# A change to a kernel

A Trainium2 kernel in raw Bass. Each change is traced through the code before it is run; then its result is given, and at the end why.

## The kernel

This version passes the check below.

~~~python
import concourse.bass as bass
from concourse import mybir
from contextlib import ExitStack
F32 = mybir.dt.float32
BF16 = mybir.dt.bfloat16
F16 = mybir.dt.float16
I32 = mybir.dt.int32
ACT = mybir.ActivationFunctionType
ALU = mybir.AluOpType
P = 128
TABLES = 26
VECS = TABLES + 1
SLOTS = 32
SHIFTS = (VECS - 1) // 2
PAIRS = VECS * SHIFTS
VECS_PER_CHUNK = 9
CHUNKS = VECS // VECS_PER_CHUNK
CHUNK = VECS_PER_CHUNK * SHIFTS
QUADS = P // 4
PER_FILL = 4
FILLS = QUADS // PER_FILL
PICKED = [0, 7, 15, 16]
ROWS = 1000
PARTS = 8
ROWS_PER_PART = ROWS // PARTS
SPLIT = 3
GATHERED = [f for f in range(TABLES) if f not in PICKED]
DENSE = len(GATHERED)
ORDER = [*GATHERED, TABLES, *PICKED]
GROUP = 4
GROUPS = [list(range(g, min(g + GROUP, DENSE + 1))) for g in range(0, DENSE + 1, GROUP)]
NG = len(GROUPS)
NP = len(PICKED)
EARLY = 2
TURN_GAPS = (NG + 1) // 2
GAPS = TURN_GAPS + 4
GRAM_GAP, PAIRS_GAP, L1_GAP, L2_GAP = range(TURN_GAPS, GAPS)
PICKS = NP * PARTS * SPLIT
PICK_SHARES = [5] * (TURN_GAPS - 1) + [6, 18, 4, 4]
PICK_SHARES.append(PICKS // 2 - sum(PICK_SHARES))
PICK_AT = [sum((PICK_SHARES * 2)[:k]) for k in range(2 * GAPS + 1)]
def picks_complete(s, *gaps):
    per_table = PARTS * SPLIT
    return [k for g in gaps for k in range(NP)
            if PICK_AT[s * GAPS + g] < (k + 1) * per_table <= PICK_AT[s * GAPS + g + 1]]
SPLIT_ORDER = [(k, a) for k0 in range(0, NP, 2) for a in range(SPLIT) for k in range(k0, min(k0 + 2, NP))]
TAKEN_ORDER = [(k, a) for k, a in SPLIT_ORDER if a < SPLIT - 1]
def pair_rows():
    rows = []
    for v in range(VECS):
        for k in range(1, SHIFTS + 1):
            a, b = sorted((ORDER[v], ORDER[(v + k) % VECS]))
            if b == TABLES:
                rows.append(P + a)
            else:
                rows.append(P + TABLES + a * TABLES - a * (a + 1) // 2 + b - a - 1)
    return rows
def dlrm_tower(nc, dense, ids, picked_ids, tables, w1_pairs, w1_dense, b1, w2, b2, w3, eye, row_of, out):
    B = dense.shape[0]
    TILES = B // P
    ROUNDS = TILES // 2
    WIDE = 2 * P
    H1, H2 = w2.shape
    M1, M2 = H1 // P, H2 // P
    dense_v = dense.rearrange("(p t) d -> p t d", t=TILES)
    ids_v = ids.rearrange("(p t) f -> p t f", t=TILES)
    out_v = out.rearrange("b o -> o b")
    ctx = ExitStack()
    with ctx:
        def sb(name, shape, dt=F32):
            return ctx.enter_context(nc.sbuf_tensor(name, shape, dt))
        def pb(name, shape):
            return ctx.enter_context(nc.psum_tensor(name, shape, F32))
        def sem(name):
            return ctx.enter_context(nc.semaphore(name))
        ident = sb("ident", [P, P])
        rowid = sb("rowid", [ROWS_PER_PART, PARTS])
        w1p = sb("w1p", [CHUNK, CHUNKS, H1])
        w1d2 = sb("w1d2", [P, 2, H1])
        w1d = sb("w1d", [P, H1])
        w2s = sb("w2s", [P, M1, H2])
        w3s = sb("w3s", [P, M2])
        b1s = sb("b1s", [P, M1])
        b2s = sb("b2s", [P, M2])
        idx = [sb(f"idx{s}", [P, TABLES], I32) for s in range(2)]
        rows = [sb(f"rows{s}", [P, DENSE + 1, P]) for s in range(2)]
        vecs = [sb(f"vecs{s}", [P, P, SLOTS]) for s in range(2)]
        blocks = sb("blocks", [P, QUADS, VECS])
        dots = sb("dots", [P, VECS + SHIFTS, SLOTS])
        packed = sb("packed", [P, PAIRS])
        pairs = sb("pairs", [CHUNK, CHUNKS, P])
        h1 = sb("h1", [P, M1, P])
        h2 = sb("h2", [P, M2, P])
        y = sb("y", [1, P, TILES])
        idb = sb("idb", [ROWS_PER_PART, NP, WIDE], I32)
        idh = sb("idh", [ROWS_PER_PART, NP, WIDE], F16)
        onehot = [sb(f"onehot{k}", [ROWS_PER_PART, PARTS, WIDE], BF16) for k in range(NP)]
        parts = [sb(f"parts{k}", [ROWS_PER_PART, PARTS, SPLIT, P], BF16) for k in range(NP)]
        picks = sb("picks", [P, NP, WIDE])
        left = [onehot[k][:, :, :].bitcast(F32) for k in range(NP)]
        shifted = dots[:, :, :].rearrange("p a b -> p (a b)")
        shifted = bass.AP(tensor=shifted.tensor, offset=shifted.offset + SLOTS,
                          ap=[list(shifted.ap[0]), [SLOTS + 1, VECS], [SLOTS, SHIFTS]])
        turned = [pb(f"turned{b}", [P, GROUP, P]) for b in range(2)]
        gram = [pb(f"gram{b}", [P, 512]) for b in range(2)]
        picked = [pb(f"picked{b}", [P, 512]) for b in range(2)]
        small = pb("small", [P, 512])
        pre1 = pb("pre1", [P, M1, P])
        pairs_ps = small[0:CHUNK, 0:CHUNKS * P].rearrange("p (c s) -> p c s", c=CHUNKS)
        pre2 = small[:, 0:M2 * P].rearrange("p (m s) -> p m s", m=M2)
        y_ps = small[0:1, CHUNKS * P:(CHUNKS + 1) * P]
        eye_landed = sem("eye_landed")
        rowid_landed = sem("rowid_landed")
        weights_landed = sem("weights_landed")
        table_landed = [sem(f"table_landed{k}") for k in range(NP)]
        part_split = sem("part_split")
        part_taken = sem("part_taken")
        early_ids_landed = sem("early_ids_landed")
        late_ids_landed = sem("late_ids_landed")
        ids_cast = sem("ids_cast")
        onehot_ready = [sem(f"onehot_ready{k}") for k in range(NP)]
        picked_full = [sem(f"picked_full{b}") for b in range(2)]
        picked_kept = [sem(f"picked_kept{b}") for b in range(2)]
        placed = sem("placed")
        idx_landed = [sem(f"idx_landed{s}") for s in range(2)]
        dense_landed = [sem(f"dense_landed{s}") for s in range(2)]
        rows_landed = [[sem(f"rows_landed{s}_{g}") for g in range(NG)] for s in range(2)]
        rows_used = [sem(f"rows_used{s}") for s in range(2)]
        gathers_begun = sem("gathers_begun")
        w1d_summed = sem("w1d_summed")
        pads_zeroed = sem("pads_zeroed")
        turned_full = [sem(f"turned_full{b}") for b in range(2)]
        turned_kept = [sem(f"turned_kept{b}") for b in range(2)]
        gram_full = [sem(f"gram_full{b}") for b in range(2)]
        gram_kept = [sem(f"gram_kept{b}") for b in range(2)]
        dots_ready = sem("dots_ready")
        packed_ready = sem("packed_ready")
        pairs_full = sem("pairs_full")
        pairs_kept = sem("pairs_kept")
        pre1_full = sem("pre1_full")
        h1_ready = sem("h1_ready")
        pre2_full = sem("pre2_full")
        h2_ready = sem("h2_ready")
        y_full = sem("y_full")
        y_kept = sem("y_kept")
        stored = sem("stored")
        WEIGHT_DMAS = 6
        PICK_USES = [(NP + 1) // 2, NP // 2]
        LATE = NP - EARLY
        def load_picked_ids(eng, first, last, r, landed):
            src = picked_ids[first:last, r, :]
            src = bass.AP(tensor=src.tensor, offset=src.offset, ap=[[0, ROWS_PER_PART]] + [list(a) for a in src.ap])
            eng.dma_start(idb[:, first:last, :], src).then_inc(landed, 16)
        block = ctx.enter_context(nc.Block())
        @block.sync
        def _(sp):
            def load_tile(i, s):
                sp.wait_ge(rows_used[s], i + 1)
                sp.dma_start(idx[s][:, :], ids_v[:, i * 2 + s, :]).then_inc(idx_landed[s], 16)
                sp.dma_start(rows[s][:, DENSE, :], dense_v[:, i * 2 + s, :]).then_inc(dense_landed[s], 16)
            def load_table(k):
                src = tables[PICKED[k]].rearrange("(p c) d -> p c d", c=PARTS)
                sp.dma_start(left[k], src).then_inc(table_landed[k], 16)
            def round_(i, builds_early):
                sp.wait_ge(onehot_ready[NP - 1], i + 1)
                load_picked_ids(sp, EARLY, NP, i + 1, late_ids_landed)
                load_tile(i + 1, 0)
                load_tile(i + 1, 1)
                if builds_early:
                    sp.wait_ge(onehot_ready[EARLY - 1], i + 2)
                    load_picked_ids(sp, 0, EARLY, i + 2, early_ids_landed)
            load_table(0)
            load_tile(0, 0)
            for k in range(1, NP):
                load_table(k)
            sp.dma_start(rowid[:, :], row_of).then_inc(rowid_landed, 16)
            load_picked_ids(sp, 0, EARLY, 0, early_ids_landed)
            load_picked_ids(sp, EARLY, NP, 0, late_ids_landed)
            sp.dma_start(ident[:, :], eye).then_inc(eye_landed, 16)
            load_tile(0, 1)
            sp.dma_start(w1d2[:, :, :], w1_dense.rearrange("(a p) n -> p a n", a=2)).then_inc(weights_landed, 16)
            sp.dma_start(w1p[:, :, :], w1_pairs.rearrange("(c p) n -> p c n", c=CHUNKS)).then_inc(weights_landed, 16)
            sp.dma_start(w2s[:, :, :], w2.rearrange("(c p) n -> p c n", p=P)).then_inc(weights_landed, 16)
            with nc.allow_non_contiguous_dma(reason="a few hundred words, once"):
                sp.dma_start(b1s[:, :], b1.rearrange("(c p) -> p c", p=P)).then_inc(weights_landed, 16)
                sp.dma_start(b2s[:, :], b2.rearrange("(c p) -> p c", p=P)).then_inc(weights_landed, 16)
                sp.dma_start(w3s[:, :], w3.rearrange("(c p) o -> p (c o)", p=P)).then_inc(weights_landed, 16)
            sp.wait_ge(onehot_ready[EARLY - 1], 1)
            load_picked_ids(sp, 0, EARLY, 1, early_ids_landed)
            with sp.Fori(0, ROUNDS - 2) as i:
                round_(i, True)
            round_(ROUNDS - 2, False)
            sp.wait_ge(y_kept, 1 + TILES)
            sp.dma_start(out_v, y[:, :, :].rearrange("o p t -> o (p t)")).then_inc(stored, 16)
            sp.wait_ge(stored, 16)
        @block.gpsimd
        def _(pool):
            for free in (*rows_used, *turned_kept, *gram_kept, *picked_kept, dots_ready, y_kept):
                pool.sem_inc(free, 1)
            with pool.Fori(0, ROUNDS) as i:
                for s in range(2):
                    pool.wait_ge(idx_landed[s], (i + 1) * 16)
                    pool.sem_inc(gathers_begun, 1)
                    for g, group in enumerate(GROUPS):
                        for v in group:
                            if v != DENSE:
                                f = ORDER[v]
                                pool.indirect_dma_start(
                                    rows[s][:, v, :], None, tables[f],
                                    bass.IndirectOffsetOnAxis(ap=idx[s][:, f:f + 1], axis=0),
                                ).then_inc(rows_landed[s][g], 16)
        def keep_turned(eng, copy, i, s, bank):
            for g, group in enumerate(GROUPS):
                r = s * NG + g
                if r % 2 == bank:
                    eng.wait_ge(turned_full[bank], i * NG + (r // 2 + 1))
                    dst = vecs[s][:, :, group[0]:group[-1] + 1].rearrange("p (q j) v -> p v j q", j=4)
                    src = turned[bank][:, 0:len(group), :].rearrange("p v (j q) -> p v j q", j=4)
                    copy(dst, src).then_inc(turned_kept[bank], 1)
        def keep_gram(eng, copy, i, s, quadrants):
            for n in range(FILLS):
                eng.wait_ge(gram_full[n % 2], i * FILLS + (s * FILLS // 2 + n // 2 + 1))
                if n == 0:
                    eng.wait_ge(dots_ready, i * 2 + (1 + s))
                for j in quadrants:
                    src = gram[n % 2][32 * j:32 * j + 32, 0:PER_FILL * 4 * VECS]
                    src = src.rearrange("p (q j v) -> p q j v", j=4, v=VECS)[:, :, j, :]
                    last = copy(blocks[32 * j:32 * j + 32, n * PER_FILL:(n + 1) * PER_FILL, :], src)
                last.then_inc(gram_kept[n % 2], 1)
        @block.scalar
        def _(act):
            for k, a in SPLIT_ORDER:
                if a == 0:
                    act.wait_ge(table_landed[k], 16)
                else:
                    act.wait_ge(part_taken, TAKEN_ORDER.index((k, a - 1)) + 1)
                nc.scalar.copy(parts[k][:, :, a, :], left[k]).then_inc(part_split, 1)
            def keep_picked(k, n):
                b = k % 2
                act.wait_ge(picked_full[b], n * PICK_USES[b] + (k // 2 + 1))
                if not (isinstance(n, int) and n == 0):
                    act.wait_ge(placed, n * 2)
                nc.scalar.copy(picks[:, k, :], picked[b][:, 0:WIDE]).then_inc(picked_kept[b], 1)
            def round_(i, picks_next):
                def place(s):
                    dst = vecs[s][:, :, DENSE + 1:VECS].rearrange("p (q j) v -> p v j q", j=4)
                    src = picks[:, :, s * P:(s + 1) * P].rearrange("p v (j q) -> p v j q", j=4)
                    nc.scalar.copy(dst, src).then_inc(placed, 1)
                for s in range(2):
                    keep_turned(act, nc.scalar.copy, i, s, 1)
                    if s == 0:
                        for b in range(2):
                            act.wait_ge(picked_kept[b], i * PICK_USES[b] + (1 + PICK_USES[b]))
                        place(0)
                    if picks_next:
                        for k in picks_complete(s, *range(TURN_GAPS)):
                            keep_picked(k, i + 1)
                    keep_gram(act, nc.scalar.copy, i, s, (0, 1))
                    if s == 0:
                        place(1)
                    if picks_next:
                        for k in picks_complete(s, GRAM_GAP):
                            keep_picked(k, i + 1)
                    act.wait_ge(dots_ready, i * 2 + (1 + s + 1))
                    nc.scalar.copy(packed[:, :].rearrange("p (v k) -> p v k", k=SHIFTS),
                                   shifted).then_inc(packed_ready, 1)
                    act.wait_ge(pairs_full, i * 2 + (s + 1))
                    nc.scalar.copy(pairs[:, :, :], pairs_ps).then_inc(pairs_kept, 1)
                    act.wait_ge(pre1_full, i * 2 + (s + 1))
                    for m in range(M1):
                        nc.scalar.activation(h1[:, m, :], pre1[:, m, :], ACT.Relu,
                                             bias=b1s[:, m:m + 1]).then_inc(h1_ready, 1)
                    if picks_next:
                        for k in picks_complete(s, PAIRS_GAP, L1_GAP):
                            keep_picked(k, i + 1)
                    act.wait_ge(pre2_full, i * 2 + (s + 1))
                    for m in range(M2):
                        nc.scalar.activation(h2[:, m, :], pre2[:, m, :], ACT.Relu,
                                             bias=b2s[:, m:m + 1]).then_inc(h2_ready, 1)
                    if picks_next:
                        for k in picks_complete(s, L2_GAP):
                            keep_picked(k, i + 1)
                    act.wait_ge(y_full, i * 2 + (s + 1))
                    nc.scalar.copy(y[:, :, bass.ds(i * 2 + s, 1)],
                                   y_ps.rearrange("o (p t) -> o p t", t=1)).then_inc(y_kept, 1)
            for k in range(NP):
                keep_picked(k, 0)
            act.wait_ge(weights_landed, 16 * WEIGHT_DMAS)
            with act.Fori(0, ROUNDS - 1) as i:
                round_(i, True)
            round_(ROUNDS - 1, False)
        @block.vector
        def _(dve):
            for s in range(2):
                nc.vector.memset(vecs[s][:, :, VECS:SLOTS], 0.0).then_inc(pads_zeroed, 1)
            def take(k, a):
                dve.wait_ge(part_split, SPLIT_ORDER.index((k, a)) + 1)
                nc.vector.tensor_tensor(left[k], left[k], parts[k][:, :, a, :],
                                        ALU.subtract).then_inc(part_taken, 1)
            def build(k, n, landed, casts):
                dve.wait_ge(landed, n * 16 + 16)
                if isinstance(n, int) and n == 0:
                    dve.wait_ge(part_split, SPLIT_ORDER.index((k, SPLIT - 1)) + 1)
                else:
                    b = k % 2
                    dve.wait_ge(picked_full[b], (n - 1) * PICK_USES[b] + (k // 2 + 1))
                nc.vector.tensor_copy(idh[:, k, :], idb[:, k, :]).then_inc(ids_cast, 1)
                dve.wait_ge(ids_cast, casts + 1)
                for c in range(PARTS):
                    last = nc.vector.tensor_scalar(onehot[k][:, c, :], idh[:, k, :], rowid[:, c:c + 1], None,
                                                   ALU.is_equal)
                last.then_inc(onehot_ready[k], 1)
            def round_(i, picks_next, builds_early):
                for s in range(2):
                    keep_turned(dve, nc.vector.tensor_copy, i, s, 0)
                    keep_gram(dve, nc.vector.tensor_copy, i, s, (2, 3))
                    for b in range(2):
                        dve.wait_ge(gram_kept[b], i * (2 * FILLS) + (1 + (s + 1) * FILLS))
                    by_vec = blocks[:, :, :].rearrange("p q v -> p v q")
                    nc.vector.transpose(dots[:, 0:VECS, :], by_vec)
                    nc.vector.transpose(dots[:, VECS:VECS + SHIFTS, :], by_vec[:, 0:SHIFTS, :]).then_inc(dots_ready, 1)
                    if s == 0 and picks_next:
                        for k in range(EARLY, NP):
                            build(k, i + 1, late_ids_landed, i * NP + (NP + EARLY + k - EARLY))
                    if s == 1 and builds_early:
                        for k in range(EARLY):
                            build(k, i + 2, early_ids_landed, i * NP + (NP + EARLY + LATE + k))
            for at, (k, a) in enumerate(TAKEN_ORDER):
                take(k, a)
                if at == 0:
                    dve.wait_ge(rowid_landed, 16)
                if a == SPLIT - 2 and k % 2 and k > 1:
                    for done in (k - 3, k - 2):
                        build(done, 0, early_ids_landed if done < EARLY else late_ids_landed, done)
            for k in range((NP - 1) // 2 * 2 - (2 if NP % 2 else 0), NP):
                build(k, 0, early_ids_landed if k < EARLY else late_ids_landed, k)
            dve.wait_ge(weights_landed, 16 * WEIGHT_DMAS)
            nc.vector.tensor_tensor(w1d[:, :], w1d2[:, 0, :], w1d2[:, 1, :], ALU.add).then_inc(w1d_summed, 1)
            for k in range(EARLY):
                build(k, 1, early_ids_landed, NP + k)
            with dve.Fori(0, ROUNDS - 2) as i:
                round_(i, True, True)
            round_(ROUNDS - 2, True, False)
            round_(ROUNDS - 1, False, False)
        @block.tensor
        def _(pe):
            def pick(n, first, last):
                for at in range(first, last):
                    k, (c, a) = at // (PARTS * SPLIT), divmod(at % (PARTS * SPLIT), SPLIT)
                    b = k % 2
                    begins, ends = at % (PARTS * SPLIT) == 0, (at + 1) % (PARTS * SPLIT) == 0
                    if begins:
                        pe.wait_ge(onehot_ready[k], n + 1)
                        pe.wait_ge(picked_kept[b], n * PICK_USES[b] + (1 + k // 2))
                    product = nc.tensor.matmul(picked[b][:, 0:WIDE], parts[k][:, c, a, :], onehot[k][:, c, :],
                                               start=begins, stop=ends)
                    if ends:
                        product.then_inc(picked_full[b], 1)
            def round_(i, picks_next):
                for s in range(2):
                    def gap(g):
                        if picks_next:
                            pick(i + 1, PICK_AT[s * GAPS + g], PICK_AT[s * GAPS + g + 1])
                    for g, group in enumerate(GROUPS):
                        r = s * NG + g
                        n = sum(v != DENSE for v in group)
                        if n:
                            pe.wait_ge(rows_landed[s][g], i * (16 * n) + 16 * n)
                        if DENSE in group:
                            pe.wait_ge(dense_landed[s], i * 16 + 16)
                        pe.wait_ge(turned_kept[r % 2], i * NG + (1 + r // 2))
                        for k, v in enumerate(group):
                            last = nc.tensor.transpose(turned[r % 2][:, k, :], rows[s][:, v, :], ident[:, :])
                        last.then_inc(turned_full[r % 2], 1)
                        if g % 2 or g == NG - 1:
                            gap(g // 2)
                    for b in range(2):
                        used = len([r for r in range((s + 1) * NG) if r % 2 == b])
                        pe.wait_ge(turned_kept[b], i * NG + (1 + used))
                    pe.wait_ge(placed, i * 2 + (s + 1))
                    four = vecs[s][:, :, :].rearrange("p (q j) v -> p q j v", j=4)
                    for n in range(FILLS):
                        pe.wait_ge(gram_kept[n % 2], i * (2 * FILLS) + (1 + s * FILLS + n // 2 * 2))
                        for k in range(PER_FILL):
                            q = n * PER_FILL + k
                            last = nc.tensor.matmul(
                                gram[n % 2][:, k * 4 * VECS:(k + 1) * 4 * VECS],
                                four[:, q, :, :].rearrange("p j v -> p (j v)"), four[:, q, :, 0:VECS],
                                start=True, stop=True)
                            if q == 0:
                                last.then_inc(rows_used[s], 1)
                        last.then_inc(gram_full[n % 2], 1)
                    gap(GRAM_GAP)
                    pe.wait_ge(packed_ready, i * 2 + (s + 1))
                    pe.wait_ge(y_kept, i * 2 + (1 + s))
                    for c in range(CHUNKS):
                        last = nc.tensor.transpose(pairs_ps[:, c, :], packed[:, c * CHUNK:(c + 1) * CHUNK], ident[:, :])
                    last.then_inc(pairs_full, 1)
                    gap(PAIRS_GAP)
                    pe.wait_ge(pairs_kept, i * 2 + (s + 1))
                    dense_t = vecs[s][:, :, DENSE].rearrange("p (q j) -> p j q", j=4)
                    for m in range(M1):
                        nc.tensor.matmul(pre1[:, m, :], w1d[:, m * P:(m + 1) * P], dense_t,
                                         start=True, stop=False)
                        for c in range(CHUNKS):
                            last = nc.tensor.matmul(pre1[:, m, :], w1p[:, c, m * P:(m + 1) * P], pairs[:, c, :],
                                                    start=False, stop=(c == CHUNKS - 1))
                    last.then_inc(pre1_full, 1)
                    gap(L1_GAP)
                    for m in range(M2):
                        for c in range(M1):
                            if m == 0:
                                pe.wait_ge(h1_ready, i * (2 * M1) + (s * M1 + c + 1))
                            last = nc.tensor.matmul(pre2[:, m, :], w2s[:, c, m * P:(m + 1) * P], h1[:, c, :],
                                                    start=(c == 0), stop=(c == M1 - 1))
                    last.then_inc(pre2_full, 1)
                    gap(L2_GAP)
                    pe.wait_ge(h2_ready, i * (2 * M2) + (s + 1) * M2)
                    for c in range(M2):
                        last = nc.tensor.matmul(y_ps, w3s[:, c:c + 1], h2[:, c, :], start=(c == 0), stop=(c == M2 - 1))
                    last.then_inc(y_full, 1)
            pick(0, 0, PICKS)
            pe.wait_ge(eye_landed, 16)
            pe.wait_ge(weights_landed, 16 * WEIGHT_DMAS)
            pe.wait_ge(w1d_summed, 1)
            pe.wait_ge(pads_zeroed, 2)
            with pe.Fori(0, ROUNDS - 1) as i:
                round_(i, True)
            round_(ROUNDS - 1, False)
def kernel(**inputs):
    import numpy as _np
    import concourse.bacc as _bacc
    from concourse import mybir as _mybir
    from concourse.bass_utils import run_bass_kernel_spmd as _run
    x = {name: _np.asarray(a) for name, a in inputs.items()}
    w1 = x["W_top1"]
    given = {"dense": x["r_dense_features"], "ids": x["ids"]}
    given |= {f"table{f}": x[f"tbl_{f}"] for f in range(TABLES)}
    rounds = x["ids"].shape[0] // (2 * P)
    given["picked_ids"] = x["ids"][:, PICKED].reshape(P, rounds, 2, NP).transpose(3, 1, 2, 0).reshape(NP, rounds, 2 * P)
    given |= {"w1_pairs": w1[_np.array(pair_rows())],
              "w1_dense": _np.concatenate([w1[:P], w1[-P:]]),
              "b1": x["b_top1"], "w2": x["W_top2"], "b2": x["b_top2"], "w3": x["W_top3"],
              "eye": _np.eye(P, dtype=_np.float32),
              "row_of": _np.arange(ROWS, dtype=_np.float32).reshape(ROWS_PER_PART, PARTS)}
    nc = _bacc.Bacc("TRN2", target_bir_lowering=False, num_devices=1)
    aps, arrays = {}, {}
    for name, a in given.items():
        a = _np.ascontiguousarray(a)
        arrays[f"in_{name}"] = a
        aps[name] = nc.dram_tensor(f"in_{name}", a.shape, _mybir.dt.from_np(a.dtype), kind="ExternalInput").ap()
    out = nc.dram_tensor("out_y", (x["ids"].shape[0], 1), _mybir.dt.float32, kind="ExternalOutput").ap()
    dlrm_tower(nc, aps["dense"], aps["ids"], aps["picked_ids"], [aps[f"table{f}"] for f in range(TABLES)], aps["w1_pairs"],
               aps["w1_dense"], aps["b1"], aps["w2"], aps["b2"], aps["w3"], aps["eye"], aps["row_of"],
               out)
    r = _run(nc, [arrays], core_ids=[0])
    return r.results[0]["out_y"]
~~~

## The check

Each version is built for the chip and then run in the instruction-level simulator with its race detector on. The run must end, and the outputs must be finite and agree with the reference within bounds. A version can fail by a data race, a semaphore race, a deadlock, NaN or inf, wrong values, a read of memory that it has not written, or a refusal by the build. The simulator fills memory that was never written with NaN and refuses most reads of bytes that still belong to an earlier tile.

## Change 1, to the kernel above

~~~diff
--- before.py
+++ after.py
@@ -32,11 +32,12 @@
 NG = len(GROUPS)
 NP = len(PICKED)
 EARLY = 2
-TURN_GAPS = (NG + 1) // 2
-GAPS = TURN_GAPS + 4
-GRAM_GAP, PAIRS_GAP, L1_GAP, L2_GAP = range(TURN_GAPS, GAPS)
+L1_GAP, TURN_GAP, PLACE_GAP, GRAM_GAP = range(4)
+GAPS = 4
+TURN_GAP_AFTER = 1
+L2_AFTER = 3
 PICKS = NP * PARTS * SPLIT
-PICK_SHARES = [5] * (TURN_GAPS - 1) + [6, 18, 4, 4]
+PICK_SHARES = [7, 6, 12]
 PICK_SHARES.append(PICKS // 2 - sum(PICK_SHARES))
 PICK_AT = [sum((PICK_SHARES * 2)[:k]) for k in range(2 * GAPS + 1)]
 def picks_complete(s, *gaps):
@@ -97,7 +98,7 @@
         onehot = [sb(f"onehot{k}", [ROWS_PER_PART, PARTS, WIDE], BF16) for k in range(NP)]
         parts = [sb(f"parts{k}", [ROWS_PER_PART, PARTS, SPLIT, P], BF16) for k in range(NP)]
         picks = sb("picks", [P, NP, WIDE])
-        left = [onehot[k][:, :, :].bitcast(F32) for k in range(NP)]
+        left = [sb(f"left{k}", [ROWS_PER_PART, PARTS, P]) for k in range(NP)]
         shifted = dots[:, :, :].rearrange("p a b -> p (a b)")
         shifted = bass.AP(tensor=shifted.tensor, offset=shifted.offset + SLOTS,
                           ap=[list(shifted.ap[0]), [SLOTS + 1, VECS], [SLOTS, SHIFTS]])
@@ -160,7 +161,7 @@
                 sp.dma_start(rows[s][:, DENSE, :], dense_v[:, i * 2 + s, :]).then_inc(dense_landed[s], 16)
             def load_table(k):
                 src = tables[PICKED[k]].rearrange("(p c) d -> p c d", c=PARTS)
-                sp.dma_start(left[k], src).then_inc(table_landed[k], 16)
+                sp.dma_start(left[k][:, :, :], src).then_inc(table_landed[k], 16)
             def round_(i, builds_early):
                 sp.wait_ge(onehot_ready[NP - 1], i + 1)
                 load_picked_ids(sp, EARLY, NP, i + 1, late_ids_landed)
@@ -169,12 +170,12 @@
                 if builds_early:
                     sp.wait_ge(onehot_ready[EARLY - 1], i + 2)
                     load_picked_ids(sp, 0, EARLY, i + 2, early_ids_landed)
+            load_tile(0, 0)
             load_table(0)
-            load_tile(0, 0)
+            sp.dma_start(rowid[:, :], row_of).then_inc(rowid_landed, 16)
+            load_picked_ids(sp, 0, EARLY, 0, early_ids_landed)
             for k in range(1, NP):
                 load_table(k)
-            sp.dma_start(rowid[:, :], row_of).then_inc(rowid_landed, 16)
-            load_picked_ids(sp, 0, EARLY, 0, early_ids_landed)
             load_picked_ids(sp, EARLY, NP, 0, late_ids_landed)
             sp.dma_start(ident[:, :], eye).then_inc(eye_landed, 16)
             load_tile(0, 1)
@@ -190,12 +191,12 @@
             with sp.Fori(0, ROUNDS - 2) as i:
                 round_(i, True)
             round_(ROUNDS - 2, False)
-            sp.wait_ge(y_kept, 1 + TILES)
+            sp.wait_ge(y_kept, TILES)
             sp.dma_start(out_v, y[:, :, :].rearrange("o p t -> o (p t)")).then_inc(stored, 16)
             sp.wait_ge(stored, 16)
         @block.gpsimd
         def _(pool):
-            for free in (*rows_used, *turned_kept, *gram_kept, *picked_kept, dots_ready, y_kept):
+            for free in (*rows_used, *turned_kept, *gram_kept, *picked_kept, dots_ready):
                 pool.sem_inc(free, 1)
             with pool.Fori(0, ROUNDS) as i:
                 for s in range(2):
@@ -234,74 +235,82 @@
                     act.wait_ge(table_landed[k], 16)
                 else:
                     act.wait_ge(part_taken, TAKEN_ORDER.index((k, a - 1)) + 1)
-                nc.scalar.copy(parts[k][:, :, a, :], left[k]).then_inc(part_split, 1)
+                nc.scalar.copy(parts[k][:, :, a, :], left[k][:, :, :]).then_inc(part_split, 1)
             def keep_picked(k, n):
                 b = k % 2
                 act.wait_ge(picked_full[b], n * PICK_USES[b] + (k // 2 + 1))
                 if not (isinstance(n, int) and n == 0):
                     act.wait_ge(placed, n * 2)
                 nc.scalar.copy(picks[:, k, :], picked[b][:, 0:WIDE]).then_inc(picked_kept[b], 1)
-            def round_(i, picks_next):
-                def place(s):
-                    dst = vecs[s][:, :, DENSE + 1:VECS].rearrange("p (q j) v -> p v j q", j=4)
-                    src = picks[:, :, s * P:(s + 1) * P].rearrange("p v (j q) -> p v j q", j=4)
-                    nc.scalar.copy(dst, src).then_inc(placed, 1)
+            def place(i, s):
+                dst = vecs[s][:, :, DENSE + 1:VECS].rearrange("p (q j) v -> p v j q", j=4)
+                src = picks[:, :, s * P:(s + 1) * P].rearrange("p v (j q) -> p v j q", j=4)
+                nc.scalar.copy(dst, src).then_inc(placed, 1)
+            def relu_h1(tiles):
+                act.wait_ge(pre1_full, tiles + 1)
+                for m in range(M1):
+                    nc.scalar.activation(h1[:, m, :], pre1[:, m, :], ACT.Relu,
+                                         bias=b1s[:, m:m + 1]).then_inc(h1_ready, 1)
+            def relu_h2(tiles):
+                act.wait_ge(pre2_full, tiles + 1)
+                for m in range(M2):
+                    nc.scalar.activation(h2[:, m, :], pre2[:, m, :], ACT.Relu,
+                                         bias=b2s[:, m:m + 1]).then_inc(h2_ready, 1)
+            def keep_y(tiles):
+                act.wait_ge(y_full, tiles + 1)
+                nc.scalar.copy(y[:, :, bass.ds(tiles, 1)],
+                               y_ps.rearrange("o (p t) -> o p t", t=1)).then_inc(y_kept, 1)
+            def round_(i, first, picks_next):
+                def keep_complete(s, *gaps):
+                    if picks_next:
+                        for k in picks_complete(s, *gaps):
+                            keep_picked(k, i + 1)
                 for s in range(2):
+                    has_last = s == 1 or not first
+                    last_tile = i * 2 + (s - 1)
+                    if has_last:
+                        relu_h1(last_tile)
                     keep_turned(act, nc.scalar.copy, i, s, 1)
+                    if has_last:
+                        relu_h2(last_tile)
+                    keep_complete(s, L1_GAP, TURN_GAP)
                     if s == 0:
                         for b in range(2):
                             act.wait_ge(picked_kept[b], i * PICK_USES[b] + (1 + PICK_USES[b]))
-                        place(0)
-                    if picks_next:
-                        for k in picks_complete(s, *range(TURN_GAPS)):
-                            keep_picked(k, i + 1)
+                        place(i, 0)
+                    keep_complete(s, PLACE_GAP)
                     keep_gram(act, nc.scalar.copy, i, s, (0, 1))
                     if s == 0:
-                        place(1)
-                    if picks_next:
-                        for k in picks_complete(s, GRAM_GAP):
-                            keep_picked(k, i + 1)
+                        place(i, 1)
+                    if has_last:
+                        keep_y(last_tile)
                     act.wait_ge(dots_ready, i * 2 + (1 + s + 1))
                     nc.scalar.copy(packed[:, :].rearrange("p (v k) -> p v k", k=SHIFTS),
                                    shifted).then_inc(packed_ready, 1)
+                    keep_complete(s, GRAM_GAP)
                     act.wait_ge(pairs_full, i * 2 + (s + 1))
                     nc.scalar.copy(pairs[:, :, :], pairs_ps).then_inc(pairs_kept, 1)
-                    act.wait_ge(pre1_full, i * 2 + (s + 1))
-                    for m in range(M1):
-                        nc.scalar.activation(h1[:, m, :], pre1[:, m, :], ACT.Relu,
-                                             bias=b1s[:, m:m + 1]).then_inc(h1_ready, 1)
-                    if picks_next:
-                        for k in picks_complete(s, PAIRS_GAP, L1_GAP):
-                            keep_picked(k, i + 1)
-                    act.wait_ge(pre2_full, i * 2 + (s + 1))
-                    for m in range(M2):
-                        nc.scalar.activation(h2[:, m, :], pre2[:, m, :], ACT.Relu,
-                                             bias=b2s[:, m:m + 1]).then_inc(h2_ready, 1)
-                    if picks_next:
-                        for k in picks_complete(s, L2_GAP):
-                            keep_picked(k, i + 1)
-                    act.wait_ge(y_full, i * 2 + (s + 1))
-                    nc.scalar.copy(y[:, :, bass.ds(i * 2 + s, 1)],
-                                   y_ps.rearrange("o (p t) -> o p t", t=1)).then_inc(y_kept, 1)
             for k in range(NP):
                 keep_picked(k, 0)
             act.wait_ge(weights_landed, 16 * WEIGHT_DMAS)
-            with act.Fori(0, ROUNDS - 1) as i:
-                round_(i, True)
-            round_(ROUNDS - 1, False)
+            round_(0, True, True)
+            with act.Fori(1, ROUNDS - 1) as i:
+                round_(i, False, True)
+            round_(ROUNDS - 1, False, False)
+            relu_h1(TILES - 1)
+            relu_h2(TILES - 1)
+            keep_y(TILES - 1)
         @block.vector
         def _(dve):
             for s in range(2):
                 nc.vector.memset(vecs[s][:, :, VECS:SLOTS], 0.0).then_inc(pads_zeroed, 1)
             def take(k, a):
                 dve.wait_ge(part_split, SPLIT_ORDER.index((k, a)) + 1)
-                nc.vector.tensor_tensor(left[k], left[k], parts[k][:, :, a, :],
+                nc.vector.tensor_tensor(left[k][:, :, :], left[k][:, :, :], parts[k][:, :, a, :],
                                         ALU.subtract).then_inc(part_taken, 1)
             def build(k, n, landed, casts):
                 dve.wait_ge(landed, n * 16 + 16)
-                if isinstance(n, int) and n == 0:
-                    dve.wait_ge(part_split, SPLIT_ORDER.index((k, SPLIT - 1)) + 1)
-                else:
+                if not (isinstance(n, int) and n == 0):
                     b = k % 2
                     dve.wait_ge(picked_full[b], (n - 1) * PICK_USES[b] + (k // 2 + 1))
                 nc.vector.tensor_copy(idh[:, k, :], idb[:, k, :]).then_inc(ids_cast, 1)
@@ -325,15 +334,12 @@
                     if s == 1 and builds_early:
                         for k in range(EARLY):
                             build(k, i + 2, early_ids_landed, i * NP + (NP + EARLY + LATE + k))
-            for at, (k, a) in enumerate(TAKEN_ORDER):
-                take(k, a)
-                if at == 0:
-                    dve.wait_ge(rowid_landed, 16)
-                if a == SPLIT - 2 and k % 2 and k > 1:
-                    for done in (k - 3, k - 2):
-                        build(done, 0, early_ids_landed if done < EARLY else late_ids_landed, done)
-            for k in range((NP - 1) // 2 * 2 - (2 if NP % 2 else 0), NP):
+            dve.wait_ge(rowid_landed, 16)
+            for k in range(NP):
                 build(k, 0, early_ids_landed if k < EARLY else late_ids_landed, k)
+                for at, step in enumerate(TAKEN_ORDER):
+                    if at * NP // len(TAKEN_ORDER) == k:
+                        take(*step)
             dve.wait_ge(weights_landed, 16 * WEIGHT_DMAS)
             nc.vector.tensor_tensor(w1d[:, :], w1d2[:, 0, :], w1d2[:, 1, :], ALU.add).then_inc(w1d_summed, 1)
             for k in range(EARLY):
@@ -346,21 +352,51 @@
         def _(pe):
             def pick(n, first, last):
                 for at in range(first, last):
-                    k, (c, a) = at // (PARTS * SPLIT), divmod(at % (PARTS * SPLIT), SPLIT)
+                    k, (a, c) = at // (PARTS * SPLIT), divmod(at % (PARTS * SPLIT), PARTS)
                     b = k % 2
                     begins, ends = at % (PARTS * SPLIT) == 0, (at + 1) % (PARTS * SPLIT) == 0
                     if begins:
                         pe.wait_ge(onehot_ready[k], n + 1)
                         pe.wait_ge(picked_kept[b], n * PICK_USES[b] + (1 + k // 2))
+                    if c == 0 and isinstance(n, int) and n == 0:
+                        pe.wait_ge(part_split, SPLIT_ORDER.index((k, a)) + 1)
                     product = nc.tensor.matmul(picked[b][:, 0:WIDE], parts[k][:, c, a, :], onehot[k][:, c, :],
                                                start=begins, stop=ends)
                     if ends:
                         product.then_inc(picked_full[b], 1)
-            def round_(i, picks_next):
+            def layer1(tiles, s):
+                pe.wait_ge(pairs_kept, tiles + 1)
+                dense_t = vecs[s][:, :, DENSE].rearrange("p (q j) -> p j q", j=4)
+                for m in range(M1):
+                    nc.tensor.matmul(pre1[:, m, :], w1d[:, m * P:(m + 1) * P], dense_t,
+                                     start=True, stop=False)
+                    for c in range(CHUNKS):
+                        last = nc.tensor.matmul(pre1[:, m, :], w1p[:, c, m * P:(m + 1) * P], pairs[:, c, :],
+                                                start=False, stop=(c == CHUNKS - 1))
+                last.then_inc(pre1_full, 1)
+            def layer2(tiles):
+                for m in range(M2):
+                    for c in range(M1):
+                        if m == 0:
+                            pe.wait_ge(h1_ready, tiles * M1 + (c + 1))
+                        last = nc.tensor.matmul(pre2[:, m, :], w2s[:, c, m * P:(m + 1) * P], h1[:, c, :],
+                                                start=(c == 0), stop=(c == M1 - 1))
+                last.then_inc(pre2_full, 1)
+            def layer3(tiles):
+                pe.wait_ge(h2_ready, tiles * M2 + M2)
+                for c in range(M2):
+                    last = nc.tensor.matmul(y_ps, w3s[:, c:c + 1], h2[:, c, :], start=(c == 0), stop=(c == M2 - 1))
+                last.then_inc(y_full, 1)
+            def round_(i, first, picks_next):
                 for s in range(2):
+                    has_last = s == 1 or not first
+                    last_tile = i * 2 + (s - 1)
                     def gap(g):
                         if picks_next:
                             pick(i + 1, PICK_AT[s * GAPS + g], PICK_AT[s * GAPS + g + 1])
+                    gap(L1_GAP)
+                    if has_last:
+                        layer1(last_tile, 1 - s)
                     for g, group in enumerate(GROUPS):
                         r = s * NG + g
                         n = sum(v != DENSE for v in group)
@@ -372,8 +408,11 @@
                         for k, v in enumerate(group):
                             last = nc.tensor.transpose(turned[r % 2][:, k, :], rows[s][:, v, :], ident[:, :])
                         last.then_inc(turned_full[r % 2], 1)
-                        if g % 2 or g == NG - 1:
-                            gap(g // 2)
+                        if g == TURN_GAP_AFTER:
+                            gap(TURN_GAP)
+                        if g == L2_AFTER and has_last:
+                            layer2(last_tile)
+                    gap(PLACE_GAP)
                     for b in range(2):
                         used = len([r for r in range((s + 1) * NG) if r % 2 == b])
                         pe.wait_ge(turned_kept[b], i * NG + (1 + used))
@@ -390,43 +429,27 @@
                             if q == 0:
                                 last.then_inc(rows_used[s], 1)
                         last.then_inc(gram_full[n % 2], 1)
+                    if has_last:
+                        layer3(last_tile)
                     gap(GRAM_GAP)
                     pe.wait_ge(packed_ready, i * 2 + (s + 1))
-                    pe.wait_ge(y_kept, i * 2 + (1 + s))
+                    if has_last:
+                        pe.wait_ge(y_kept, i * 2 + s)
                     for c in range(CHUNKS):
                         last = nc.tensor.transpose(pairs_ps[:, c, :], packed[:, c * CHUNK:(c + 1) * CHUNK], ident[:, :])
                     last.then_inc(pairs_full, 1)
-                    gap(PAIRS_GAP)
-                    pe.wait_ge(pairs_kept, i * 2 + (s + 1))
-                    dense_t = vecs[s][:, :, DENSE].rearrange("p (q j) -> p j q", j=4)
-                    for m in range(M1):
-                        nc.tensor.matmul(pre1[:, m, :], w1d[:, m * P:(m + 1) * P], dense_t,
-                                         start=True, stop=False)
-                        for c in range(CHUNKS):
-                            last = nc.tensor.matmul(pre1[:, m, :], w1p[:, c, m * P:(m + 1) * P], pairs[:, c, :],
-                                                    start=False, stop=(c == CHUNKS - 1))
-                    last.then_inc(pre1_full, 1)
-                    gap(L1_GAP)
-                    for m in range(M2):
-                        for c in range(M1):
-                            if m == 0:
-                                pe.wait_ge(h1_ready, i * (2 * M1) + (s * M1 + c + 1))
-                            last = nc.tensor.matmul(pre2[:, m, :], w2s[:, c, m * P:(m + 1) * P], h1[:, c, :],
-                                                    start=(c == 0), stop=(c == M1 - 1))
-                    last.then_inc(pre2_full, 1)
-                    gap(L2_GAP)
-                    pe.wait_ge(h2_ready, i * (2 * M2) + (s + 1) * M2)
-                    for c in range(M2):
-                        last = nc.tensor.matmul(y_ps, w3s[:, c:c + 1], h2[:, c, :], start=(c == 0), stop=(c == M2 - 1))
-                    last.then_inc(y_full, 1)
             pick(0, 0, PICKS)
             pe.wait_ge(eye_landed, 16)
             pe.wait_ge(weights_landed, 16 * WEIGHT_DMAS)
             pe.wait_ge(w1d_summed, 1)
             pe.wait_ge(pads_zeroed, 2)
-            with pe.Fori(0, ROUNDS - 1) as i:
-                round_(i, True)
-            round_(ROUNDS - 1, False)
+            round_(0, True, True)
+            with pe.Fori(1, ROUNDS - 1) as i:
+                round_(i, False, True)
+            round_(ROUNDS - 1, False, False)
+            layer1(TILES - 1, 1)
+            layer2(TILES - 1)
+            layer3(TILES - 1)
 def kernel(**inputs):
     import numpy as _np
     import concourse.bacc as _bacc
~~~

### Trace

1. Hunks in diff order.
 - Constants: four gaps per tile (L1 0, TURN 1, PLACE 2, GRAM 3) and new `PICK_SHARES`.
 - `left`: own F32 buffers instead of views of `onehot`; the `sp` load names them.
 - `sp` start-up order changes.
 - `y_kept` loses its initial increment, and the `sp` wait becomes `TILES`.
 - ACT: `place`, `relu_h1`, `relu_h2`, `keep_y` and `keep_complete` are reordered; layers of the last tile run inside the next tile (`h1_ready`, `h2_ready`, `y_kept`, `picked_kept`, `placed`).
 - DVE: prologue interleaves `build` and `take`; a `part_split` wait leaves `build`.
 - PE: `pick` goes part by part with a `part_split` wait; `layer1`, `layer2`, `layer3` move; the gaps move; the loop starts at 1 with round 0 peeled.

2. Constants. NP = 4, PARTS = 8, SPLIT = 3, so PICKS = 96 and half is 48. Shares are 7, 6, 12 and 48 − 25 = 23. `PICK_AT` is 0, 7, 13, 25, 48, 55, 61, 73, 96. A table ends at 24, 48, 72 and 96. So `picks_complete` gives k = 0 in PLACE of s = 0 (13 < 24 <= 25), k = 1 in GRAM of s = 0 (25 < 48 <= 48), k = 2 in PLACE of s = 1 (61 < 72 <= 73) and k = 3 in GRAM of s = 1.

3. `left` as new buffers. Each is 8·128·4 = 4096 bytes a partition, 16 KiB over four. H1, H2 and B are not printed; with H1 = 512 and H2 = 256 the rest comes near 136 KiB plus 512 bytes per tile of `y`. The Trainium skill gives about 208 KiB usable. The total cannot be formed exactly, and nothing printed points to an overflow.

4. Does dropping the `part_split` wait in `build` expose `onehot`? That wait kept the one-hot write off the aliased table. With `left` separate, `onehot[k]` has no other writer in the prologue. For later trips the `picked_full` wait remains. `rowid` is waited on before the first `build`. No hazard here.

5. Prologue order. `SPLIT_ORDER` begins (0,0), (1,0), (0,1), (1,1), (0,2), (1,2). DVE runs build 0, take (0,0), take (1,0), build 1, take (0,1), take (1,1), and so on, two takes per build. ACT's copy (0,1) waits `part_taken` 1, and take (0,1) waits `part_split` 3. These chains advance without a cycle. PE waits `SPLIT_ORDER.index((k, a)) + 1` before the first matmul on each part, so the parts are written before they are read.

6. `y_kept` and the `small` bank. For tile t the PE requires `y_kept >= i * 2 + s`, which is t, and tiles 0 to t−1 give exactly t copies. The final `sp` wait `TILES` matches. `layer2` comes after `pairs_kept` in `layer1`, `layer3` after `h2_ready`, and the pair transposes after `y_kept`; PE and ACT therefore alternate in that bank, closed by those three waits.

7. `vecs[s]` column DENSE is read by `layer1` one tile late. The next writer is `keep_turned` two tiles later, after a `turned_full` from PE transposes issued after that `layer1`. PE matmuls complete in program order, so this reuse is ordered. `pre1` is reused only after `layer2` waited on all of `h1_ready` for the last tile.

8. The moved ACT sequence in round 0, s = 0, picks_next True. In order: `keep_turned`; `keep_complete(0, L1_GAP, TURN_GAP)`, which is empty; the `picked_kept` waits; `place(i, 0)`; `keep_complete(s, PLACE_GAP)`; `keep_gram`; `place(i, 1)`. Before `place(0, 0)` ACT needs `picked_kept[b]` at 0·2 + 1 + 2 = 3. The pool's 1 plus two prologue copies per bank give 3, so it passes and `placed` becomes 1.

9. Next is `keep_complete(0, PLACE_GAP)`, by step 2 `keep_picked(0, 1)`. It waits `picked_full[0]` at 1·2 + 1 = 3. PE's picks for n = 1 run to 25 by its PLACE gap, and the 24th raises this semaphore to 3, provided `onehot_ready[0]` reaches 2; `build(0, 1, ...)` in the DVE prologue gives that. The wait passes.

10. `keep_picked` then runs `if not (isinstance(n, int) and n == 0):` with `act.wait_ge(placed, n * 2)`. Here n = 1, so it needs `placed >= 2`. Can anything raise `placed` to 2? Its only increment is in `place`, an ACT instruction, and the pool's list of initial increments does not name `placed`. The second increment is `place(i, 1)`, which stands after `keep_gram` in the same ACT stream, behind this wait. ACT waits on itself.

11. Was that so before? The old shares put the boundaries at 5, 10, 16, 34, so k = 0 ended in the old GRAM gap, whose `keep_picked` stood after `place(1)`. The old order met the wait; the new gap puts the end of table 0 before `place(i, 1)`.

12. Could the others free it? PE passes `placed >= 1` and fills gram banks 0 and 1. Its third fill (n = 2) waits for `gram_kept[0]`, which needs ACT's `keep_gram` as well as DVE's. ACT never gets there, so PE stops, then DVE at its `gram_full` waits, and `sp` at `y_kept`. ScalarE's queue is strict FIFO by the Trainium skill, so nothing overtakes the wait.

13. Weighing. The self-wait of step 10 is met on every schedule in the first round. The prologue before it showed no unordered access in steps 4 and 5, and the space sum leaves a small unknown. The forecast is a hang: ACT stuck at `placed >= 2` while holding the instruction that would raise it.

Verdict before the run: it deadlocks (chance of passing: 2 in 100).

### Result

The version deadlocked.

~~~text
DeadlockException: Deadlock detected!
simulate(): machine quiescent with 45 timeline(s) still parked — deadlock:
  core 0 I-1351: parked on SemWait { wait: SyncWait { sync_type: semaphore, id: 148, ant_name: Some("gram_kept0"), wait_mode: sem_ge_imm, wait_value: Some(3), wait_reg: None }, receive_overhead_ns: 29 }
  core 0 I-225: parked on SemWait { wait: SyncWait { sync_type: semaphore, id: 122, ant_name: Some("idx_landed1"), wait_mode: sem_ge_reg, wait_value: None, wait_reg: Some("Pool_tmp_154") }, receive_overhead_ns: 8 }
  core 0 I-2292: parked on SemWait { wait: SyncWait { sync_type: semaphore, id: 138, ant_name: Some("rows_used1"), wait_mode: sem_ge_reg, wait_value: None, wait_reg: Some("SP_tmp_89") }, receive_overhead_ns: 0 }
[cut]
~~~

## Trying a fix

Step 10 found it, and step 12 predicted this message: PE's third fill waits for `gram_kept0` at 0 + 1 + 2 = 3, while `idx_landed1` and `rows_used1` starve behind it. The message is cut before any `placed` line. `place(i, 1)` must precede the PLACE-gap keep.

~~~diff
--- before.py
+++ after.py
@@ -279,8 +279,7 @@
                             act.wait_ge(picked_kept[b], i * PICK_USES[b] + (1 + PICK_USES[b]))
                         place(i, 0)
+                        place(i, 1)
                     keep_complete(s, PLACE_GAP)
                     keep_gram(act, nc.scalar.copy, i, s, (0, 1))
-                    if s == 0:
-                        place(i, 1)
                     if has_last:
                         keep_y(last_tile)
~~~

Both increments of `placed` now precede `keep_picked(0, i + 1)`, and the `picked_kept` waits cover all of `picks`. The earlier write to `vecs[1]` is safe: the previous round's `keep_gram` waited for the last gram reads, and `layer1` reads another column. PE's wait for the first placement may see both increments, but ACT makes them in order. The remaining risk is a fault in the delayed layers that the early hang hid; their counts agree. Chance of passing: 90 in 100.

The patched version passed the check.

The run confirms the repair in the simulator; the patched version was not run on a chip. It cures the fault: the `placed` wait stays, with both increments ahead of it. It gives up ACT's start on `keep_gram` before the second placement. Shares that end table 0 in `GRAM_GAP` are another place to mend. The try says "step 12 predicted this message", but that step put `sp` at `y_kept`; the message shows `rows_used1`.

## Why change 1 failed

A wait in an in-order stream can be met only by increments issued earlier in it or by another engine. `placed` has no incrementer but ACT, and ScalarE's queue is strict FIFO by the Trainium skill. The old `PICK_SHARES` protected these lines: table 0 ended in `GRAM_GAP`, whose keep stood after `place(1)`. A chip would hang too (not run), since the code alone decides it.

The trace in hindsight. The forecast was right, for the real cause. Steps 8 to 10 decided it.

Step 12 is false in "and `sp` at `y_kept`": SP parks at `rows_used1`, in `load_tile(i + 1, 1)` of its first loop trip, long before the `y_kept` wait.

The gap table, `PICK_AT`, the prologue counts and the old boundaries recount correctly. Step 3 rested on assumed `H1` and `H2`; the version reached simulation, so the space doubt is settled. The patched version keeps the new `left`, the prologue order, the delayed layers and the `y_kept` counts, so the check accepts those too.

To carry over. When work shares are redistributed among gaps of a software pipeline, recompute which gap each unit ends in, and check that every wait of the consumer placed there is met by increments issued earlier in its own in-order stream or by another engine that can still advance.
